# A change to a kernel

A Trainium2 kernel in raw Bass. Each change is traced through the code before it is run; then its result is given, and at the end why.

## The inputs

From the reference program:

~~~python
kernel_name = 'mk_adaln_d4_jaxref_r8_b0dc43'
~~~

The reference program's inputs, by name, type and shape:

~~~text
L0_attn_x: float32 [16, 256, 128]
L0_attn_w_qkv: float32 [128, 384]
L0_attn_w_out: float32 [128, 128]
L0_attn_bandha_gate: float32 [16, 8]
L0_ffn_gate_w: float32 [64, 128]
L0_ffn_gate_bias: float32 [64]
L0_ffn_w_gate: float32 [64, 128, 64]
L0_ffn_w_up: float32 [64, 128, 64]
L0_ffn_w_down: float32 [64, 64, 128]
L0_c: float32 [16, 128]
L0_wmod: float32 [128, 768]
L1_attn_Wq: float32 [128, 256]
L1_attn_Wk: float32 [128, 256]
L1_attn_Wv: float32 [128, 256]
L1_attn_Wo: float32 [256, 128]
L1_attn_lambda_q1: float32 [16, 8]
L1_attn_lambda_k1: float32 [16, 8]
L1_attn_lambda_q2: float32 [16, 8]
L1_attn_lambda_k2: float32 [16, 8]
L1_attn_rms_scale: float32 [16]
L1_ffn_Wfc_s: float32 [128, 512]
L1_ffn_bfc_s: float32 [512]
L1_ffn_Wproj_s: float32 [512, 128]
L1_ffn_bproj_s: float32 [128]
L1_ffn_Wr: float32 [128, 8]
L1_ffn_Wfc: float32 [8, 128, 512]
L1_ffn_bfc: float32 [8, 512]
L1_ffn_Wproj: float32 [8, 512, 128]
L1_ffn_bproj: float32 [8, 128]
L1_c: float32 [16, 128]
L1_wmod: float32 [128, 768]
L2_attn_Wq: float32 [128, 128]
L2_attn_bq: float32 [128]
L2_attn_Wk: float32 [8, 128]
L2_attn_Wv: float32 [8, 128]
L2_attn_bv: float32 [8]
L2_attn_Wo: float32 [128, 128]
L2_attn_bo: float32 [128]
L2_ffn_g1: float32 [128]
L2_ffn_g2: float32 [128]
L2_ffn_wq: float32 [128, 128]
L2_ffn_wk: float32 [128, 32]
L2_ffn_wv: float32 [128, 32]
L2_ffn_wo: float32 [128, 128]
L2_ffn_gate: float32 [128, 4]
L2_ffn_w1: float32 [4, 128, 384]
L2_ffn_w2: float32 [4, 384, 128]
L2_ffn_w3: float32 [4, 128, 384]
L2_c: float32 [16, 128]
L2_wmod: float32 [128, 768]
L3_attn_ln1_w: float32 [128]
L3_attn_ln1_b: float32 [128]
L3_attn_wq: float32 [128, 128]
L3_attn_bq: float32 [128]
L3_attn_wk: float32 [128, 128]
L3_attn_bk: float32 [128]
L3_attn_wv: float32 [128, 128]
L3_attn_bv: float32 [128]
L3_attn_wo: float32 [128, 128]
L3_attn_bo: float32 [128]
L3_attn_ln2_w: float32 [128]
L3_attn_ln2_b: float32 [128]
L3_attn_fc_w: float32 [128, 512]
L3_attn_fc_b: float32 [512]
L3_attn_proj_w: float32 [512, 128]
L3_attn_proj_b: float32 [128]
L3_ffn_w_router: float32 [8, 128]
L3_ffn_w1: float32 [8, 128, 176]
L3_ffn_w2: float32 [8, 176, 128]
L3_ffn_w3: float32 [8, 128, 176]
L3_c: float32 [16, 128]
L3_wmod: float32 [128, 768]
~~~

## The kernel

This version passes the check below. Parts that the changes do not touch are left out, as marked.

~~~python
from contextlib import ExitStack
import numpy as np
import concourse.bass as bass
from concourse import mybir
P = 128
F32 = mybir.dt.float32
BF16 = mybir.dt.bfloat16
ALU = mybir.AluOpType
ACT = mybir.ActivationFunctionType
AX = mybir.AxisListType.X
NB, T, D = 16, 256, 128
NTOK = NB * T
# ... lines 13 to 54 left out
        self.nc, self.ctx, self.ins = nc, ctx, ins
# ... lines 56 to 60 left out
        self.HT = self.sb("HT", [P, NTOK])
# ... lines 62 to 64 left out
        self.ONES = self.sb("ONES", [P, P])
        self.counts = {k: 0 for k in ("in", "act", "step", "run", "pos", "val", "t", "hi", "res", "mid", "lo", "z", "tm")}
        self.bank = [ctx.enter_context(nc.psum_tensor(f"bank{i}", [P, 512], F32)) for i in range(8)]
        self.ID = self.CST[:, C_ID:C_ID + P]
        self.MEAN = self.CST[:, C_MEAN:C_MEAN + P]
    def sb(self, name, shape, dt=F32, ctx=None):
        return (ctx or self.ctx).enter_context(self.nc.sbuf_tensor(name, shape, dt))
    def sem(self, name):
        if name not in self.sems:
            self.sems[name] = self.ctx.enter_context(self.nc.semaphore(name))
        return self.sems[name]
def start_phase(c, x_in):
    nc, b = c.nc, c.bank
    G = 4
    NG = NTOK // (G * P)
    with ExitStack() as ctx:
# ... lines 81 to 83 left out
        SG = c.sb("SGm", [P, 4, 2, NB], ctx=ctx)
# ... lines 85 to 144 left out
def end_phase(c, out):
    nc, b = c.nc, c.bank
    G = 4
    NG = NTOK // (G * P)
# ... lines 149 to 175 left out
        self.sem, self.base, self.per = sem, 0, 1
    def value(self, b, k=None):
        return b * self.per + (self.base + (self.per if k is None else k))
def after(eng, signal, b, k=None):
    value = signal.value(b, k)
    if not isinstance(value, int) or value > 0:
        eng.wait_ge(signal.sem, value)
def signals(c, **per):
    found = []
    for name, n in per.items():
        s = c.free.pop() if c.free else Signal(c.sem(name))
        s.per = n
        found.append(s)
    return found
def close(c, found, n=NB):
    for s in found:
        s.base += n * s.per
    c.free.extend(reversed(found))
def attention_phase(c, cfg):
    nc, bank = c.nc, c.bank
    NH, HK, HV, VW = cfg["NH"], cfg["HK"], cfg["HV"], cfg["VW"]
# ... lines 197 to 205 left out
    HG = NH // 2
# ... lines 207 to 212 left out
    S_BANK, V_BANK = (bank[0], bank[1], bank[5]), bank[4]
# ... lines 214 to 220 left out
    LEAD = cfg["lead"]
    with ExitStack() as ctx:
        sb = lambda name, shape, dt=F32: c.sb(cfg["name"] + name, shape, dt, ctx)
        QH = sb("QH", [KROWS, LEAD, NH, T], BF16)
        KH = sb("KH", [KROWS, LEAD, HK, T], BF16)
# ... lines 226 to 235 left out
        M2 = sb("M2", [HG, 2, 2, T], BF16)
        ZR = sb("ZR", [NH, T], BF16)
        GO = sb("GO", [1, 2])
        QC, KC = sb("QC", [P, T], BF16), sb("KC", [P, T], BF16)
        CTS = sb("CTS", [P, 2, T])
        RC = sb("RC", [P, 2, 4 * PK])
        CX = sb("CX", [P, LEAD, 2, cfg["CW"] // VW, VW])
        CTT = sb("CTT", [P, R2, T])
        TMP = sb("TMP", [P, T])
        WQ = sb("WQ", [P, (2 if rope else 1) * R * P])
        WK = sb("WK", [P, (2 if rope else 1) * (R * P if HK > 1 else HD)])
        WV = sb("WV", [P, SV * VW])
        WO = sb("WO", [P, R2, D])
        COL = sb("COL", [P, 4])
        if cfg.get("bv"):
            BV = sb("BV", [P, SV * VW])
        if cfg.get("gate"):
            HM, OH, SG, SGM, GATE = sb("HM", [P, P]), sb("OH", [P, T]), sb("SG", [P, 1]), sb("SGM", [P, P]), sb("GATE", [P, T])
# ... lines 254 to 259 left out
        w_in, zeroed, vx_ones, sg_ready, sgm_ready, gate_mm, gate_ready, ls_ready, le_ready, lam_ready = (
# ... lines 261 to 264 left out
        S = signals(c, mean_ready=int(centered), xc_ready=int(centered), sq_ready=1, var_ready=1, ve_ready=1, rs_ready=1, dg_ready=1, bc_ready=1,
# ... lines 266 to 279 left out
        loads = [(WQ[:, :], cfg["wq"]), (WK[:, :], cfg["wk"]), (WV[:, :], cfg["wv"]),
# ... lines 281 to 296 left out
        has = lambda stage, t: not isinstance(t, int) or 0 <= t + stage < NB
        tok = lambda b: slice(b * T, (b + 1) * T) if isinstance(b, int) else bass.ds(b * T, T)
        one = lambda b: slice(b, b + 1) if isinstance(b, int) else bass.ds(b, 1)
        LOOPED = (NB - 1 - LEAD) // LEAD * LEAD
        def steps(eng, step):
            for t in range(-LEAD, 1):
                step(t, t % LEAD)
            with eng.Fori(0, LOOPED // LEAD) as i:
                for k in range(1, LEAD + 1):
                    step(i * LEAD + k, k % LEAD)
            for t in range(LOOPED + 1, NB + 1):
                step(t, t % LEAD)
# ... lines 309 to 357 left out
            def step(t, m):
                if isinstance(t, int) and t <= 0 and has(LEAD - 1, t):
                    sp.wait_ge(zeroed, 2)
                    sp.wait_ge(rows_ready, 4 * (t + LEAD - 1) + 2)
                if has(LEAD - 1, t):
                    b, j = t + LEAD - 1, (m + LEAD - 1) % LEAD
                    for r in range(R):
                        after(sp, st_ready, b - LEAD)
                        heads = slice(16 * r, 16 * r + 16)
                        kheads = slice(16 * r, 16 * r + min(HK, 16))
                        group = lambda n: slice(HD * n, HD * n + HD)
                        first_q, first_k = (0, 2, 4), (0, 1, 3)
                        for a, ready, sent in ((0, hi_ready, high_sent[r]), (1, mid_ready, mid_sent[r]), (2, lo_ready, parts_sent[r])):
                            after(sp, ready, b, r + 1)
                            if r == a == 0:
                                for z in range(2):
                                    sp.dma_start(QH[MAX0 + z:MAX0 + z + 1, j, :, :], ZR[:, :]).then_inc(parts_sent[0].sem, 16)
                            sp.dma_start(QH[group(first_q[a]), j, heads, :], SPL[:, r, a, 0, :]).then_inc(sent.sem, 16)
                            sp.dma_start(KH[group(first_k[a]), j, kheads, :], SPL[0:KR, r, a, 1, :]).then_inc(sent.sem, 16)
                        for a, sent in ((0, high_sent[r]), (1, mid_sent[r])):
                            after(sp, sent, b)
                            for n, pair in enumerate(PAIRS):
                                if pair[0] == a and n != first_q[a]:
                                    sp.dma_start(QH[group(n), j, heads, :], QH[group(first_q[a]), j, heads, :]).then_inc(parts_sent[r].sem, 16)
                                if pair[1] == a and n != first_k[a]:
                                    sp.dma_start(KH[group(n), j, kheads, :], KH[group(first_k[a]), j, kheads, :]).then_inc(parts_sent[r].sem, 16)
# ... lines 384 to 500 left out
        def _(pe):
# ... lines 502 to 561 left out
            def step(t, m):
                for h in range(NH):
# ... lines 564 to 613 left out
                    if has(-1, t):
                        b = t - 1
                        if h == L_CTT:
# ... lines 617 to 621 left out
                            for n in range(2):
                                for r in range(R2):
                                    src = CX[:, (m - 1) % LEAD, n, :, :].rearrange("p h d -> p (h d)")[:, r * P:(r + 1) * P]
# ... lines 625 to 644 left out
        def _(v):
            def fill(j, parts):
                if j == 0:
                    v.wait_ge(rows_in, 32)
                for part in parts:
                    rows = (slice(32, 64), slice(64, KROWS))[part // 2]
                    dst, src, n = ((QH, QC, NH), (KH, KC, HK))[part % 2]
# ... lines 652 to 796 left out
def tok(b, n=T):
    return slice(b * n, (b + 1) * n) if isinstance(b, int) else bass.ds(b * n, n)
def one(b):
    return slice(b, b + 1) if isinstance(b, int) else bass.ds(b, 1)
def norm_phase(c, cfg, NT, LG=None, prefetch=()):
    nc, bank, SRC, centered = c.nc, c.bank, cfg["nsrc"], cfg["ncentered"]
    E = cfg.get("E", 0) if LG is not None else 0
    with ExitStack() as ctx:
        sb = lambda name, shape, dt=F32: c.sb(cfg["name"] + "n" + name, shape, dt, ctx)
# ... lines 806 to 808 left out
        COL, WR = sb("COL", [P, 2]), sb("WR", [P, max(E, 1)])
        S = signals(c, n_mean=int(centered), n_xc=int(centered), n_sq=1, n_var=1, n_ve=1, n_rs=1, n_dg=1, n_bc=1, n_xn=1,
                    n_h=1, n_copied=1, n_logits=int(E > 0), n_lg=int(E > 0))
        mean, xc, sq, var, ve, rs, dg, bc, xn, hr, copied, logits, lg = S
        w_in = c.sem(cfg["name"] + "n_w_in")
        loads = ([(COL[:, 0:1], cfg["ngain"])] if cfg.get("ngain") else []) \
            + ([(COL[:, 1:2], cfg["nshift"])] if cfg.get("nshift") else []) + ([(WR[:, :], cfg["wr"])] if E else [])
        has = lambda stage, t: not isinstance(t, int) or 0 <= t + stage < NB
        def steps(eng, step):
            for t in range(8):
                step(t, t % 4)
            with eng.Fori(0, 2) as i:
                for k in range(8, 12):
                    step(i * 4 + k, k % 4)
            for t in range(16, NB + 4):
                step(t, t % 4)
# ... lines 825 to 839 left out
            def step(t, m):
                busy(2)
                if has(0, t) and centered:
                    after(pe, xc, t - 2)
                    pe.matmul(bank[m % 2][:, 0:T], c.MEAN, SRC[:, tok(t)], start=True, stop=True).then_inc(mean.sem, 1)
                if has(-3, t):
                    b, d = t - 3, (m - 3) % 2
                    after(pe, dg, b)
                    after(pe, xn, b - 2)
                    for n in range(2):
                        mm = pe.matmul(bank[4 + d][:, n * P:(n + 1) * P], c.ONES[:, :], DG[:, d, n, :], start=True, stop=True)
                    mm.then_inc(bc.sem, 1)
                busy(2)
                if has(-1, t):
                    d = (m - 1) % 2
                    after(pe, sq, t - 1)
                    after(pe, ve, t - 3)
                    for n in range(2):
                        mm = pe.matmul(bank[2 + d][:, n:n + 1], SQ[:, d, n * P:(n + 1) * P], c.MEAN[:, 0:1], start=True, stop=True)
                    mm.then_inc(var.sem, 1)
                busy(2)
                if E and has(-4, t):
                    b = t - 4
                    after(pe, hr, b)
                    after(pe, lg, b - 1)
                    for n in range(2):
                        mm = pe.matmul(bank[6][:, n * E:(n + 1) * E], H[:, m % 4, n * P:(n + 1) * P], WR[:, :],
                                       start=True, stop=True)
                    mm.then_inc(logits.sem, 1)
# ... lines 869 to 871 left out
            def step(t, m):
                if has(-1, t):
                    d = (m - 1) % 2
                    after(pool, ve, t - 1)
                    after(pool, dg, t - 3)
                    nc.gpsimd.tensor_tensor(RS[:, d, :], VE[:, d, :], c.HALF[:, 0:2], ALU.pow).then_inc(rs.sem, 1)
# ... lines 878 to 880 left out
            def step(t, m):
                if has(0, t):
                    if centered:
                        after(act, xc, t)
                    after(act, var, t - 2)
                    nc.scalar.activation(SQ[:, m % 2, :], XC[:, m, :] if centered else SRC[:, tok(t)], ACT.Square).then_inc(sq.sem, 1)
                if has(-4, t):
                    after(act, hr, t - 4)
                    nc.scalar.copy(NT[:, tok(t - 4)], H[:, m % 4, :]).then_inc(copied.sem, 1)
# ... lines 890 to 935 left out
NT_TILES = NTOK // P
def combine_phase(c, cfg, LG, CB3, CBF):
    nc, bank, E, name = c.nc, c.bank, cfg["E"], cfg["name"]
    N = NT_TILES
    G = 8
    with ExitStack() as ctx:
        sb = lambda nm, shape, dt=F32: c.sb(name + "c" + nm, shape, dt, ctx)
# ... lines 943 to 945 left out
        KEY = sb("KEY", [P, N, GG])
        RK, SELG, CMP = sb("RK", [P, N, GG]), sb("SELG", [P, N, GG]), sb("CMP", [P, N, GG, GG])
# ... lines 948 to 951 left out
        if E == 64:
            SFC, BIAS, M8 = sb("SFC", [P, N, E]), sb("BIAS", [P, E]), sb("M8", [P, N, 8])
            T1, SEL = sb("T1", [P, N, E]), sb("SEL", [P, N, E])
            M1, M2, CNT, GB = (sb(nm, [P, N, 8]) for nm in ("M1", "M2", "CNT", "GB"))
# ... lines 956 to 962 left out
        loads = [(BIAS[:, :], "rbias")] if E == 64 else []
# ... lines 964 to 971 left out
        def _(act):
# ... lines 973 to 977 left out
            for k in range(NK + 1):
# ... lines 979 to 987 left out
                if k >= 1:
# ... lines 989 to 994 left out
                    nc.scalar.copy(CB3[32:32 + EP, pl, t], TM[0:EP, k % 2, :]).then_inc(r_mid, 1)
# ... lines 996 to 1015 left out
        def _(v):
            count = [b0["step"]]
            def then(ins):
                count[0] += 1
                ins.then_inc(r_step, 1)
# ... lines 1021 to 1029 left out
            if loads:
                v.wait_ge(r_in, b0["in"] + 16 * len(loads))
# ... lines 1032 to 1106 left out
def experts_phase(c, cfg, NT, W1, W3, W2, CB3, CBF, w_in, nw):
    nc, bank, name = c.nc, c.bank, cfg["name"]
    NCH, sel, glu, fn = cfg["NCH"], cfg["sel"], cfg["glu"], cfg["fn"]
    F = 512
    NI = NTOK // F
    new = [s is not None and (m == 0 or sel[m - 1] != s) for m, s in enumerate(sel)]
    NBC = sum(new)
    kth = [sum(new[:m + 1]) - 1 for m in range(NCH)]
    gated = [s is not None for s in sel]
    NGT = sum(gated)
# ... lines 1117 to 1120 left out
    with ExitStack() as ctx:
        sb = lambda nm, shape, dt=F32: c.sb(name + "e" + nm, shape, dt, ctx)
        SG, HS, T1 = sb("SG", [P, 2, F]), sb("HS", [P, 4, F]), sb("T1", [P, F])
        SELB = sb("SELB", [P, max(NBC, 1), P], BF16)
        COL, FB, BPJ, TMP = sb("COL", [P, 1]), sb("FB", [P, NCH]), sb("BPJ", [8, P]), sb("TMP", [P, T])
# ... lines 1126 to 1131 left out
        S = signals(c, e_g=NCH, e_u=NCH * int(glu), e_act=NCH, e_bc=NBC, e_t1=NCH * int(glu), e_hs=NGT, e_dn=NCH,
# ... lines 1133 to 1139 left out
        def steps(eng, step):
            for i in range(2):
                step(i, i)
            with eng.Fori(0, (NI - 2) // 2) as k:
                for j in range(2):
                    step(k * 2 + (2 + j), j)
        block = ctx.enter_context(nc.Block())
        @block.sync
        def _(sp):
            for dst, src in small:
                sp.dma_start(dst, c.ins[src]).then_inc(s_in, 16)
        @block.gpsimd
        def _(pool):
            if NBC:
                nc.gpsimd.dma_start(SELB[:, :, :].rearrange("p k x -> p (k x)"), c.ins[cfg["selector"]]).then_inc(sel_in, 16)
            if cfg.get("rows"):
# ... lines 1156 to 1160 left out
                pool.wait_ge(rows_out, 16 * 2 * NT_TILES)
        @block.tensor
        def _(pe):
            pe.wait_ge(w_in, 16 * nw)
# ... lines 1165 to 1184 left out
            def down(i, j, m):
# ... lines 1186 to 1193 left out
                if m == NCH - 1 and CBF is not None:
                    pe.matmul(bank[6 + j][:, :], BPJ[:, :], CBF[:, tok(i, F)], start=False, stop=True).then_inc(y_ready.sem, 1)
            def step(i, j):
                for m in range(NCH):
                    up(i, j, m)
                    if m >= 2:
                        down(i, j, m - 2)
                    elif not isinstance(i, int) or i > 0:
                        down(i - 1, 1 - j, NCH - 2 + m)
# ... lines 1203 to 1206 left out
        def _(act):
            act.wait_ge(s_in, 16 * len(small))
            def step(i, j):
                for m in range(NCH):
                    q = (j * NCH + m) % 2
                    after(act, g_ready, i, m + 1)
                    if glu:
                        after(act, t1_ready, i, m - 1)
                    elif gated[m]:
                        after(act, hs_ready, i - 1 if m == 0 else i, gi[(m - 1) % NCH])
                    if not gated[m]:
                        slot_used(act, i, m)
                    dst = HS[:, m % 4, :] if not gated[m] else SG[:, q, :]
                    nc.scalar.activation(dst, bank[q][:, :], fn, bias=FB[:, m:m + 1] if cfg.get("hbias") else 0.0)\
                        .then_inc(act_done.sem, 1)
            steps(act, step)
        @block.vector
        def _(v):
            v.wait_ge(s_in, 16 * len(small))
            def finish(i, j):
                after(v, y_ready if CBF is not None else dn_done, i)
                for n in range(2):
                    b = i * 2 + n
                    y = bank[6 + j][:, n * T:(n + 1) * T]
                    g = c.MOD[:, l, cfg["gmod"], one(b)]
                    if cfg.get("ybias") or cfg.get("plus"):
                        after(v, y_used, i, n)
                        if cfg.get("plus"):
                            v.scalar_tensor_tensor(TMP[:, :], y, COL[:, 0:1], c.HT[:, tok(b)], ALU.add, ALU.add).then_inc(y_tmp.sem, 1)
                        else:
                            v.tensor_scalar(TMP[:, :], y, COL[:, 0:1], None, ALU.add).then_inc(y_tmp.sem, 1)
                        after(v, y_tmp, i, n + 1)
                        y = TMP[:, :]
                    v.scalar_tensor_tensor(c.XT[:, tok(b)], y, g, c.XT[:, tok(b)], ALU.mult, ALU.add).then_inc(y_used.sem, 1)
            def step(i, j):
                for m in range(NCH):
                    q = (j * NCH + m) % 2
                    if m == 2 and (not isinstance(i, int) or i > 0):
                        finish(i - 1, 1 - j)
                    if not gated[m]:
                        continue
                    after(v, act_done, i, m + 1)
                    a = SG[:, q, :]
                    if glu:
                        after(v, u_ready, i, m + 1)
                        after(v, hs_ready, i, gi[m])
                        v.tensor_tensor(T1[:, :], a, bank[2 + q][:, :], ALU.mult).then_inc(t1_ready.sem, 1)
                        after(v, t1_ready, i, m + 1)
                        a = T1[:, :]
                    after(v, bc_ready, i, kth[m] + 1)
                    slot_used(v, i, m)
                    v.tensor_tensor(HS[:, m % 4, :], a, bank[4 + (j * NBC + kth[m]) % 2][:, :], ALU.mult).then_inc(hs_ready.sem, 1)
# ... lines 1259 to 1390 stand in the diff
        NCH, E = cfg["NCH"], cfg.get("E")
        NT = sb("NT", [P, NTOK])
        W1, W2 = sb("W1", [P, NCH * P]), sb("W2", [P, NCH, P])
        W3 = sb("W3", [P, NCH * P]) if cfg["glu"] else None
        w_in = c.sem(cfg["name"] + "w_in")
        loads = [(W1[:, :], cfg["w1"], w_in), (W2[:, :, :].rearrange("p m d -> p (m d)"), cfg["w2"], w_in)]
        if cfg["glu"]:
            loads.append((W3[:, :], cfg["w3"], w_in))
        CB3 = sb("CB3", [P, 2 if E == 64 else 1, NTOK], BF16) if E else None
        CBF = sb("CBF", [8, NTOK]) if cfg.get("ebias") else None
        with ExitStack() as inner:
            LG = c.sb(cfg["name"] + "LG", [P, NT_TILES, E], F32, inner) if E else None
# ... lines 1403 to 1406 left out
def sparse_ffn(c, cfg):
    nc, bank = c.nc, c.bank
    E, N, CAP = 64, NT_TILES, cfg["CAP"]
    G, NQ, AHEAD = 8, 16, 8
    ROW, DUMMY = D + E, P
    NC4 = N // 4
    with ExitStack() as outer:
# ... lines 1414 to 1416 left out
        w_in = c.sem("s_w_in")
# ... lines 1418 to 1420 left out
        NT = c.HT
        with ExitStack() as ctx:
            sb = lambda nm, shape, dt=F32: c.sb("r" + nm, shape, dt, ctx)
            LG = sb("LG", [P, N, E])
# ... lines 1425 to 1428 left out
            BIAS, M8 = sb("BIAS", [P, E]), sb("M8", [P, N, 8])
            M1, M2, CNT, GB, KEY, RK, SELG = (sb(nm, [P, N, 8]) for nm in ("M1", "M2", "CNT", "GB", "KEY", "RK", "SELG"))
# ... lines 1431 to 1442 left out
            S = signals(c, s_r_in=48, s_zeroed=4, s_zero_out=64, s_xw_out=64, s_pb=1, s_x_turned=8, s_x_copied=8, s_sel=1, s_run=N - 1,
# ... lines 1444 to 1451 left out
            def _(sp):
                sp.dma_start(BIAS[:, :], c.ins["rbias"]).then_inc(r_in.sem, 16)
                sp.dma_start(TAB[:, :], c.ins["slots"]).then_inc(r_in.sem, 16)
                sp.dma_start(DG[:, :, :].rearrange("p n e -> p (n e)").bitcast(F32), c.ins["tiles"]).then_inc(r_in.sem, 16)
                after(sp, zeroed, 0, 1)
                for a in range(2):
                    sp.dma_start(ACC[a].rearrange("(p n) d -> p n d", p=P),
                                 ZT[:, :].unsqueeze(1).to_broadcast([P, N + 1, D])).then_inc(zero_out.sem, 16)
# ... lines 1460 to 1474 left out
            def _(act):
                nc.scalar.activation(PB[:, :, :], LG[:, :, :], ACT.Sigmoid).then_inc(pb_ready.sem, 1)
                for g in range(8):
                    after(act, x_turned, 0, g + 1)
                    nc.scalar.copy(XTM[:, 4 * g:4 * g + 4, 0:D], bank[g % 2][:, :].rearrange("p (n d) -> p n d", n=4)).then_inc(x_copied.sem, 1)
# ... lines 1480 to 1508 left out
            def _(v):
                count = [0]
                def then(ins):
                    count[0] += 1
                    ins.then_inc(step_done.sem, 1)
# ... lines 1514 to 1569 left out
                for k in range(4):
                    part = slice(k * NC4, (k + 1) * NC4)
# ... lines 1572 to 1592 left out
                v.tensor_tensor(LH, TS[:, :, :].unsqueeze(2).to_broadcast([P, 8, 8, 16]),
                                TAB[:, 8:16].unsqueeze(1).unsqueeze(3).to_broadcast([P, 8, 8, 16]), ALU.mult).then_inc(lh_ready.sem, 1)
# ... lines 1595 to 1599 left out
        with ExitStack() as ctx:
# ... lines 1601 to 1611 left out
            def _(pool):
                def gather(e):
                    q = e // 4
                    nc.gpsimd.indirect_dma_start(XG[:, q % AHEAD, e % 4, :], None, XW[:, :], bass.IndirectOffsetOnAxis(IDX[:, e:e + 1], 0),
                                                 bounds_check=DUMMY + NTOK - 1, oob_is_err=True).then_inc(rows_in[q % AHEAD], 16)
                def scatter(e):
                    if e >= 2:
                        pool.wait_ge(added[e % 2], 16 * (e // 2))
                    nc.gpsimd.indirect_dma_start(ACC[e % 2][:, :], bass.IndirectOffsetOnAxis(IDX[:, e:e + 1], 0), Y[:, e // 4 % 4, e % 4, :], None,
                                                 bounds_check=DUMMY + NTOK - 1, oob_is_err=True, compute_op=ALU.add).then_inc(added[e % 2], 16)
# ... lines 1622 to 1630 left out
            def _(pe):
                pe.wait_ge(w_in, 32)
# ... lines 1633 to 1690 left out
            def _(v):
# ... lines 1692 to 1718 left out
                def update(g):
                    after(v, sum_turned, 0, g + 1)
                    for n in range(2):
                        b = 2 * g + n
                        v.scalar_tensor_tensor(c.XT[:, tok(b)], bank[g % 2][:, n * T:(n + 1) * T], c.MOD[:, l, cfg["gmod"], one(b)], c.XT[:, tok(b)],
                                               ALU.mult, ALU.add).then_inc(x_updated.sem, 1)
# ... lines 1725 to 1741 left out
def routed_ffn(c, cfg):
    nc, bank = c.nc, c.bank
    E, N, G, TILE = 8, NT_TILES, 8, 2 * P
    TILES = 2 * NTOK // TILE + E
    ROW, DUMMY, RING = D + 2, P, 8
    NCH = 36
    l = cfg["layer"]
    NT = c.HT
    I32 = mybir.dt.int32
    with ExitStack() as outer:
        ob = lambda nm, shape, dt=F32: c.sb("g" + nm, shape, dt, outer)
        W1, W2 = ob("W1", [P, 4 * P]), ob("W2", [P, NCH, P])
        w_in, rows_out, sums_zero = c.sem("g_w_in"), c.sem("g_rows_out"), c.sem("g_sums_zero")
# ... lines 1755 to 1761 left out
        with ExitStack() as ctx:
            sb = lambda nm, shape, dt=F32: c.sb("u" + nm, shape, dt, ctx)
            LG = sb("LG", [P, N, E])
            norm_phase(c, cfg, NT, LG, [(W1[:, :], "w1_1s", w_in), (W2[:, :, :].rearrange("p m d -> p (m d)"), cfg["w2"], w_in)])
            PB, KEY, W = sb("PB", [P, N, E]), sb("KEY", [P, N, E]), sb("W", [P, N, E])
            RK, SELG, CMP = sb("RK", [P, N, E]), sb("SELG", [P, N, E]), sb("CMP", [P, N, E, E])
# ... lines 1768 to 1775 left out
            S = signals(c, g_tab=16, g_zeroed=3, g_zero_out=16 * 5, g_shifted=1, g_exp=1, g_turned=8, g_copied=8, g_sel=1, g_pos=1, g_w=1,
# ... lines 1777 to 1801 left out
            def _(act):
                after(act, shifted, 0, 1)
                nc.scalar.activation(PB[:, :, :], PB[:, :, :], ACT.Exp).then_inc(exp_done.sem, 1)
                for g in range(8):
# ... lines 1806 to 1808 left out
                    nc.scalar.copy(XTM[:, 1, 4 * g:4 * g + 4, 0:D], rows).then_inc(x_copied.sem, 1)
                for g in range(8):
                    after(act, w_turned, 0, g + 1)
                    nc.scalar.copy(CBF[0:E, tok(g, 512)], bank[2 + g % 2][0:E, :]).then_inc(w_copied.sem, 1)
# ... lines 1813 to 1833 left out
            def _(v):
                count = [0]
                def then(ins):
                    count[0] += 1
                    ins.then_inc(step_done.sem, 1)
# ... lines 1839 to 1896 left out
        experts_phase(c, dict(cfg, name="f1", NCH=4, sel=[None] * 4, glu=False, hbias="hb1s", rows=(XTM, SLOT, XS, rows_out)),
                      NT, W1, None, W2[:, 32:36, :], None, CBF, w_in, 2)
        with ExitStack() as ctx:
# ... lines 1900 to 1912 left out
            def _(sp):
                sp.dma_start(FB[:, :], c.ins["hb1r"]).then_inc(b_in.sem, 16)
# ... lines 1915 to 1929 left out
            def _(pool):
                pool.wait_ge(sums_zero, 16 * 4)
                for j in range(TILES):
                    after(pool, y_copied, 0, j + 1)
                    for a in range(2):
                        if j:
                            pool.wait_ge(added[a], ADDED0 + 16 * j)
                        nc.gpsimd.indirect_dma_start(ACC[a][:, :], bass.IndirectOffsetOnAxis(ID2[:, j % 4, a:a + 1], 0), Y[:, j % 4, a, :], None,
                                                     bounds_check=DUMMY + NTOK - 1, oob_is_err=True, compute_op=ALU.add).then_inc(added[a], 16)
# ... lines 1939 to 1994 left out
            def _(v):
# ... lines 1996 to 2014 left out
                def update(g):
                    after(v, sum_turned, 0, g + 1)
                    for n in range(2):
                        b = 2 * g + n
                        v.scalar_tensor_tensor(c.XT[:, tok(b)], bank[g % 2][:, n * T:(n + 1) * T], c.MOD[:, l, cfg["gmod"], one(b)], c.XT[:, tok(b)],
                                               ALU.mult, ALU.add).then_inc(x_updated.sem, 1)
# ... lines 2021 to 2030 left out
def build(nc, ins, out):
    with ExitStack() as ctx:
# ... lines 2033 to 2037 left out
        hnorm = dict(nsrc=c.HT, ncentered=True, neps=1e-5)
        rms = dict(nsrc=c.HT, ncentered=False, neps=1.1920928955078125e-07)
        attention_phase(c, dict(ln, name="a0", lead=4, first_score=-11, score_slots=16, nmq=(-3, 8), layer=0, NH=16, HK=16, HV=16, VW=8, CW=128, causal=True,
                                gate="gate0", wq="wq0", wk="wk0", wv="wv0", wo="wo0", src=c.XT, dst=c.XT))
        sparse_ffn(c, dict(xnorm, name="f0", layer=0, nmod=3, gmod=5, wr="wr0", E=64, CAP=128, w2="w2_0"))
        attention_phase(c, dict(ln, name="a1", lead=3, first_score=0, score_slots=28, nmq=(16, 28), layer=1, NH=32, HK=32, HV=16, VW=16, CW=256, causal=True, diff=True,
                                cscale="cscale", wq="wq1", wk="wk1", wv="wv1", wo="wo1", src=c.XT, dst=c.XT))
        routed_ffn(c, dict(xnorm, name="f1", layer=1, nmod=3, gmod=5, wr="wr1", E=8, fn=ACT.Gelu_apprx_tanh,
                           w1="w1_1", w2="w2_1", ybias="yb1", ebias="eb1"))
        attention_phase(c, dict(ln, name="a2", lead=3, first_score=0, score_slots=13, nmq=(8, 13), layer=2, NH=16, HK=1, HV=1, VW=8, CW=128, causal=False,
                                bq="bq2", bv="bv2", bo="bo2", wq="wq2", wk="wk2", wv="wv2", wo="wo2", src=c.XT, dst=c.XT))
        norm_phase(c, dict(xnorm, name="h2", layer=2, nmod=3), c.HT)
        attention_phase(c, dict(name="a4", lead=4, first_score=-11, score_slots=16, nmq=(-3, 8), layer=2, centered=False, eps=rms["neps"], NH=16, HK=16, HV=4, VW=8, CW=128,
                                causal=True, rope=True, plain=True, gain="g1", wq="wq4", wk="wk4", wv="wv4", wo="wo4",
                                src=c.HT, dst=c.HT))
        ffn(c, dict(rms, name="f2", layer=2, gmod=5, ngain="g2", wr="wr2", E=4, renorm=True, NCH=12,
                    sel=[m // 3 for m in range(12)], glu=True, fn=ACT.Silu, w1="w1_2", w3="w3_2", w2="w2_2",
                    selector="sel2", plus=True))
# ... lines 2056 to 2063 stand in the diff
                    sel=list(range(11)), glu=True, fn=ACT.Silu, w1="w1_3", w3="w3_3", w2="w2_3", selector="sel3"))
        end_phase(c, out)
def layout(x):
    f = lambda a: np.ascontiguousarray(np.asarray(a))
    heads = lambda w, n: f(w.reshape(-1, n // 16, 16, HD).transpose(0, 1, 3, 2).reshape(w.shape[0], -1))
    col = lambda a: f(np.asarray(a).reshape(-1, 1))
    i = {"consts": constants(), "x": f(x["L0_attn_x"]), "zero": np.zeros((P, 1), np.float32)}
    for l in range(4):
# ... lines 2072 to 2089 left out
    for n, key in enumerate(("q1", "k1", "q2", "k2")):
        i[f"lam{n}"] = f(np.broadcast_to(x[f"L1_attn_lambda_{key}"].reshape(1, -1), (P, 128)))
    i["cscale"] = col(np.tile(x["L1_attn_rms_scale"], 8))
    i["wq2"], i["wk2"], i["wv2"], i["wo2"] = heads(x["L2_attn_Wq"].T, 16), f(x["L2_attn_Wk"].T), f(np.tile(x["L2_attn_Wv"].T, 2)), f(x["L2_attn_Wo"].T)
    i["bq2"] = col(x["L2_attn_bq"].reshape(16, 8).T)
    i["bv2"] = f(np.broadcast_to(np.tile(x["L2_attn_bv"], 2), (P, 16)))
    i["bo2"] = col(x["L2_attn_bo"])
    swap = lambda w: w.reshape(D, -1, 2, HD // 2)[:, :, ::-1].reshape(w.shape)
    wq, wk = x["L2_ffn_wq"], np.repeat(x["L2_ffn_wk"].reshape(D, 4, HD), 4, axis=1).reshape(D, -1)
    i["wq4"] = f(np.concatenate([heads(wq, 16), heads(swap(wq), 16)], 1))
# ... lines 2100 to 2107 stand in the diff
    down = lambda w: f(w.reshape(-1, P, D).transpose(1, 0, 2).reshape(P, -1))
    chunks = lambda b: f(b.reshape(-1, P).T)
    i["w13_0"], i["w2_0"] = up(np.concatenate([x["L0_ffn_w_gate"], x["L0_ffn_w_up"]], 2)), down(x["L0_ffn_w_down"])
    i["slots"], i["tiles"] = slot_tables(), bits16(np.broadcast_to(np.repeat(np.arange(NT_TILES), 64), (P, NT_TILES * 64)))
    i["wr0"], i["rbias"] = f(x["L0_ffn_gate_w"].T), f(np.broadcast_to(x["L0_ffn_gate_bias"], (P, 64)))
    i["w1_1"], i["w1_1s"] = up(x["L1_ffn_Wfc"]), f(x["L1_ffn_Wfc_s"])
    i["w2_1"] = f(np.concatenate([down(x["L1_ffn_Wproj"]), down(x["L1_ffn_Wproj_s"])], 1))
    i["hb1r"], i["hb1s"] = chunks(x["L1_ffn_bfc"]), chunks(x["L1_ffn_bfc_s"])
    p = np.arange(P, dtype=np.float32)[:, None]
    i["tiles8"] = f(np.concatenate([P + p * NT_TILES + np.arange(NT_TILES)[None, :], np.broadcast_to(np.arange(40)[None, :], (P, 40)), p], 1).astype(np.float32))
    i["wr1"], i["yb1"], i["eb1"] = f(x["L1_ffn_Wr"]), col(x["L1_ffn_bproj_s"]), f(x["L1_ffn_bproj"])
    i["w1_2"], i["w3_2"], i["w2_2"], i["wr2"] = up(x["L2_ffn_w1"]), up(x["L2_ffn_w3"]), down(x["L2_ffn_w2"]), f(x["L2_ffn_gate"])
    i["w1_3"], i["w3_3"], i["w2_3"], i["wr3"] = up(x["L3_ffn_w1"]), up(x["L3_ffn_w3"]), down(x["L3_ffn_w2"]), f(x["L3_ffn_w_router"].T)
    i["w1_4"], i["w2_4"] = f(x["L3_attn_fc_w"]), down(x["L3_attn_proj_w"])
# ... lines 2122 to 2127 stand in the diff
    for k in range(8):
        s[:, k], s[:, 8 + k], s[:, 16 + k] = e == k, a == k, (e == k) * np.where(w, 1.0, 32.0)
    s[:, 24], s[:, 25], s[:, 26] = r + 1, r, 96 - r
    return s
def selector(E, width, n):
    s = np.zeros((P, n, P), np.float32)
    for m in range(n):
        for p in range(P):
            s[(m * P + p) // width % 32:P:32, m, p] = 1.0
    return s.reshape(P, -1)
def kernel(**inputs):
# ... lines 2139 to 2142 left out
    ins = {n: nc.dram_tensor(f"in_{n}", a.shape, mybir.dt.from_np(a.dtype), kind="ExternalInput").ap()
# ... lines 2144 to 2148 left out
~~~

## The check

Each version is built for the chip and then run in the instruction-level simulator with its race detector on. The run must end, and the outputs must be finite and agree with the reference within bounds. A version can fail by a data race, a semaphore race, a deadlock, NaN or inf, wrong values, a read of memory that it has not written, or a refusal by the build. The simulator fills memory that was never written with NaN and refuses most reads of bytes that still belong to an earlier tile.

## Change 1, to the kernel above

~~~diff
--- before.py
+++ after.py
@@ -1259,132 +1259,180 @@
             steps(v, step)
             finish(NI - 1, 1)
     close(c, S, NI)
-def linear_attention_phase(c, NT):
+def linear_attention_phase(c, NT, loaded):
     nc, bank = c.nc, c.bank
-    N = NT_TILES
+    F, NG, E = 512, NTOK // 512, 8
+    WQKV, WO, COLS, LIN, w_in = loaded
+    SAME_D, SAME_H, TO_E = LIN[:, 0:P], LIN[:, P:2 * P], lambda e: LIN[:, 2 * P + 7 - e:3 * P + 7 - e]
+    Q_BANK, K_BANK, V_BANK, KV_BANK, NUM_BANK, DEN_BANK, O_BANK = bank[0], bank[1], bank[2], bank[3:5], bank[5], bank[6], bank[7]
+    ON_POOL = (3, 6)
     with ExitStack() as ctx:
         sb = lambda nm, shape, dt=F32: c.sb("l" + nm, shape, dt, ctx)
-        WQKV, BIAS, WO, BO = sb("WQKV", [P, 384]), sb("BIAS", [1, 384]), sb("WO", [P, P]), sb("BO", [P, 1])
-        X, V, RL, EX, FQK = sb("X", [P, 2, P]), sb("V", [P, 2, P]), sb("RL", [P, 256]), sb("EX", [P, 256]), sb("F", [P, 2, 256])
-        M1, M2 = sb("M1", [P, 2, 8, 8, 16]), sb("M2", [P, 16, 8, 8])
-        KV, KS, NUM, DQ = sb("KV", [P, 8, 8]), sb("KS", [P, 8]), sb("NUM", [P, 16, 8]), sb("DQ", [P, 16, 8])
-        DN, RD, AT, ATT = sb("DN", [P, 16]), sb("RD", [P, 16]), sb("AT", [P, 2, P]), sb("ATT", [P, P])
-        w_in = c.sem("l_w_in")
-        S = signals(c, l_x=1, l_p=1, l_v=1, l_rl=1, l_ex=1, l_f=1, l_m1=1, l_kv=1, l_ks=1, l_m2=1, l_num=1,
-                    l_dq=1, l_dn=2, l_rd=1, l_at=1, l_t=1, l_att=1, l_o=1, l_y=1)
-        xr, pr, vr, rl, ex, fr, m1, kv, ks, m2, num, dq, dn, rd, at, tr, att, orr, yr = S
-        has = lambda stage, t: not isinstance(t, int) or 0 <= t + stage < N
-        def steps(eng, step):
-            for t in range(-2, 2):
-                step(t, t % 2)
-            with eng.Fori(0, (N - 4) // 2) as i:
-                for k in range(2, 4):
-                    step(i * 2 + k, k % 2)
-            for t in range(N - 2, N + 1):
-                step(t, t % 2)
-        loads = [(WQKV[:, :], "wqkv3"), (BIAS[:, :], "bqkv3"), (WO[:, :], "wo3"), (BO[:, :], "bo3")]
+        V, VB = sb("V", [P, 2, F]), sb("VB", [P, 2, E, F])
+        EX, RL, FQ, FK = sb("EX", [P, 2, F]), sb("RL", [P, 2, F]), sb("FQ", [P, 2, F]), sb("FK", [P, 2, F])
+        PD, NM, DQ, RD, AT = sb("PD", [P, 4, F]), sb("NM", [P, 3, F]), sb("DQ", [P, F]), sb("RD", [P, F]), sb("AT", [P, F])
+        S = signals(c, l_q=1, l_k=1, l_v=1, l_vc=1, l_vb=16 * 8, l_ex=2, l_rl=2, l_f=2, l_pv=E - len(ON_POOL), l_pp=len(ON_POOL), l_kv=E,
+                    l_ks=1, l_dq=1, l_den=1, l_rd=4, l_n=E, l_num=E, l_at=1, l_o=1, l_y=1, l_de=1)
+        qr, kr, vr, vc, vb, ex, rl, fr, pv, pp, kv, ks, dq, den, rd, nr, num, at, orr, yr, de = S
+        made_by = lambda e: (pp, sum(n in ON_POOL for n in range(e + 1))) if e in ON_POOL else (pv, sum(n not in ON_POOL for n in range(e + 1)))
         block = ctx.enter_context(nc.Block())
         @block.sync
         def _(sp):
-            for dst, src in loads:
-                sp.dma_start(dst, c.ins[src]).then_inc(w_in, 16)
+            for g in range(NG):
+                after(sp, vc, g)
+                after(sp, pv, g - 2)
+                after(sp, pp, g - 2)
+                for d in range(8):
+                    sp.dma_start(VB[d:P:8, g % 2, :, :], V[:, g % 2, :]).then_inc(vb.sem, 16)
         @block.scalar
         def _(act):
-            def step(t, p):
-                if has(1, t):
-                    after(act, pr, t + 1)
-                    after(act, fr, t)
-                    qk = bank[1 - p][:, 0:256]
-                    nc.scalar.activation(EX[:, :], qk, ACT.Exp).then_inc(ex.sem, 1)
-                    nc.scalar.activation(RL[:, :], qk, ACT.Relu).then_inc(rl.sem, 1)
-                    after(act, m1, t - 1)
-                    nc.scalar.copy(V[:, 1 - p, :], bank[1 - p][:, 256:384]).then_inc(vr.sem, 1)
-                if has(-1, t):
-                    after(act, tr, t - 1)
-                    after(act, orr, t - 2)
-                    nc.scalar.copy(ATT[:, :], bank[2][:, 0:P]).then_inc(att.sem, 1)
-                if has(2, t):
-                    b, j = t + 2, p
-                    after(act, pr, b - 2)
-                    nc.scalar.copy(X[:, j, :], NT[:, tok(b, P)]).then_inc(xr.sem, 1)
-            steps(act, step)
+            act.wait_ge(w_in, 16 * 4)
+            for g in range(NG):
+                after(act, vr, g)
+                after(act, vb, g - 2)
+                nc.scalar.activation(V[:, g % 2, :], V_BANK[:, :], ACT.Identity, bias=COLS[:, 2:3]).then_inc(vc.sem, 1)
+                for n, (ready, src) in enumerate(((kr, K_BANK), (qr, Q_BANK))):
+                    after(act, ready, g)
+                    after(act, fr, g - 1, n + 1)
+                    nc.scalar.activation(EX[:, n, :], src[:, :], ACT.Exp, bias=COLS[:, 1 - n:2 - n]).then_inc(ex.sem, 1)
+                    nc.scalar.activation(RL[:, n, :], src[:, :], ACT.Relu, bias=COLS[:, 1 - n:2 - n]).then_inc(rl.sem, 1)
         @block.tensor
         def _(pe):
-            pe.wait_ge(w_in, 16 * len(loads))
-            def step(t, p):
-                if has(-1, t):
-                    b, j = t - 1, 1 - p
-                    after(pe, at, b)
-                    after(pe, att, b - 1)
-                    pe.transpose(bank[2][:, 0:P], AT[:, j, :], c.ID).then_inc(tr.sem, 1)
-                    after(pe, att, b)
-                    after(pe, yr, b - 1)
-                    pe.matmul(bank[3][:, 0:P], WO[:, :], ATT[:, :], start=True, stop=True).then_inc(orr.sem, 1)
-                if has(2, t):
-                    b, j = t + 2, p
-                    after(pe, xr, b)
-                    after(pe, vr, b - 2)
-                    pe.matmul(bank[j][:, 0:384], c.ONES[0:1, :], BIAS[:, :], start=True, stop=False)
-                    pe.matmul(bank[j][:, 0:384], X[:, j, :], WQKV[:, :], start=False, stop=True).then_inc(pr.sem, 1)
-            steps(pe, step)
+            pe.wait_ge(w_in, 16 * 4)
+            def project(g, ready, out, n):
+                if g >= NG:
+                    return
+                after(pe, (rl, rl, vc)[n], g - 1, (2, 1, 1)[n])
+                pe.matmul(out[:, :], WQKV[:, n * P:(n + 1) * P], NT[:, tok(g, F)], start=True, stop=True).then_inc(ready.sem, 1)
+            def spread(g, e):
+                after(pe, made_by(e)[0], g, made_by(e)[1])
+                if e >= 2:
+                    after(pe, nr, g, e - 1)
+                else:
+                    after(pe, nr, g - 1, e + 7)
+                pe.matmul(KV_BANK[e % 2][:, :], SAME_D, PD[:, e % 4, :], start=True, stop=True).then_inc(kv.sem, 1)
+            def gather(g, e):
+                after(pe, nr, g, e + 1)
+                if e == 0:
+                    after(pe, at, g - 1)
+                pe.matmul(NUM_BANK[:, :], TO_E(e), NM[:, e % 3, :], start=(e == 0), stop=(e == E - 1)).then_inc(num.sem, 1)
+            def finish(g):
+                after(pe, at, g)
+                after(pe, yr, g - 1)
+                pe.matmul(O_BANK[:, :], WO[:, :], AT[:, :], start=True, stop=True).then_inc(orr.sem, 1)
+            project(0, vr, V_BANK, 2)
+            project(0, kr, K_BANK, 1)
+            project(0, qr, Q_BANK, 0)
+            for g in range(NG):
+                after(pe, fr, g, 1)
+                after(pe, rd, g - 1)
+                pe.matmul(DEN_BANK[:, :], SAME_D, FK[:, g % 2, :], start=True, stop=True).then_inc(ks.sem, 1)
+                spread(g, 0)
+                project(g + 1, vr, V_BANK, 2)
+                spread(g, 1)
+                if g:
+                    finish(g - 1)
+                gather(g, 0)
+                spread(g, 2)
+                after(pe, dq, g)
+                pe.matmul(DEN_BANK[:, :], SAME_H, DQ[:, :], start=True, stop=True).then_inc(den.sem, 1)
+                gather(g, 1)
+                spread(g, 3)
+                project(g + 1, kr, K_BANK, 1)
+                gather(g, 2)
+                spread(g, 4)
+                project(g + 1, qr, Q_BANK, 0)
+                for e in range(3, E - 2):
+                    gather(g, e)
+                    spread(g, e + 2)
+                gather(g, E - 2)
+                gather(g, E - 1)
+            finish(NG - 1)
+        def product(eng, g, e):
+            if e == 0:
+                after(eng, vb, g)
+            if e in (0, ON_POOL[0]):
+                after(eng, fr, g, 1)
+            if e in (ON_POOL[0],):
+                after(eng, vb, g)
+            if e >= 4:
+                after(eng, kv, g, e - 3)
+            else:
+                after(eng, kv, g - 1, e + 5)
+            eng.tensor_tensor(PD[:, e % 4, :], VB[:, g % 2, e, :], FK[:, g % 2, :], ALU.mult).then_inc(made_by(e)[0].sem, 1)
         @block.gpsimd
         def _(pool):
-            def step(t, p):
-                if has(1, t):
-                    b, j = t + 1, 1 - p
-                    fk = FQK[:, j, P:2 * P].rearrange("p (h d) -> p d h", d=8).unsqueeze(2).to_broadcast([P, 8, 8, 16])
-                    vv = V[:, j, :].rearrange("p (h e) -> p e h", e=8).unsqueeze(1).to_broadcast([P, 8, 8, 16])
-                    after(pool, vr, b)
-                    after(pool, fr, b)
-                    after(pool, kv, b - 2)
-                    nc.gpsimd.tensor_tensor(M1[:, j, :, :, :], fk, vv, ALU.mult).then_inc(m1.sem, 1)
-            steps(pool, step)
+            for g in range(NG):
+                for e in ON_POOL:
+                    product(nc.gpsimd, g, e)
         @block.vector
         def _(v):
-            v.wait_ge(w_in, 16 * len(loads))
-            def step(t, p):
-                if has(1, t):
-                    b, j = t + 1, 1 - p
-                    after(v, rl, b)
-                    after(v, m1, b - 2)
-                    after(v, m2, b - 2)
-                    v.scalar_tensor_tensor(FQK[:, j, :], EX[:, :], 1.0, RL[:, :], ALU.min, ALU.add).then_inc(fr.sem, 1)
-                if has(0, t):
-                    after(v, m1, t)
-                    after(v, m2, t - 1)
-                    v.tensor_reduce(KV[:, :, :], M1[:, p, :, :, :], AX, ALU.add).then_inc(kv.sem, 1)
-                    after(v, dq, t - 1)
-                    v.tensor_reduce(KS[:, :], FQK[:, p, P:2 * P].rearrange("p (h d) -> p d h", d=8), AX, ALU.add).then_inc(ks.sem, 1)
-                if has(0, t):
-                    fq = FQK[:, p, 0:P].rearrange("p (h d) -> p h d", d=8).unsqueeze(2).to_broadcast([P, 16, 8, 8])
-                    kve = KV[:, :, :].rearrange("p d e -> p e d").unsqueeze(1).to_broadcast([P, 16, 8, 8])
-                    after(v, ks, t)
-                    v.tensor_tensor(DQ[:, :, :], FQK[:, p, 0:P].rearrange("p (h d) -> p h d", d=8),
-                                    KS[:, :].unsqueeze(1).to_broadcast([P, 16, 8]), ALU.mult).then_inc(dq.sem, 1)
-                    after(v, kv, t)
-                    after(v, num, t - 1)
-                    v.tensor_tensor(M2[:, :, :, :], fq, kve, ALU.mult).then_inc(m2.sem, 1)
-                    after(v, dq, t)
-                    v.tensor_reduce(DN[:, :], DQ[:, :, :], AX, ALU.add).then_inc(dn.sem, 1)
-                    after(v, m2, t)
-                    v.tensor_reduce(NUM[:, :, :], M2[:, :, :, :], AX, ALU.add).then_inc(num.sem, 1)
-                    after(v, dn, t, 1)
-                    v.tensor_scalar(DN[:, :], DN[:, :], 1e-6, None, ALU.add).then_inc(dn.sem, 1)
-                    after(v, dn, t)
-                    v.reciprocal(RD[:, :], DN[:, :]).then_inc(rd.sem, 1)
-                if has(-1, t):
-                    b = t - 1
-                    after(v, orr, b)
-                    v.scalar_tensor_tensor(c.HT[:, tok(b, P)], bank[3][:, 0:P], BO[:, 0:1], c.HT[:, tok(b, P)], ALU.add, ALU.add)\
-                        .then_inc(yr.sem, 1)
-                if has(0, t):
-                    after(v, num, t)
-                    after(v, rd, t)
-                    after(v, tr, t - 2)
-                    v.tensor_tensor(AT[:, p, :].rearrange("p (h e) -> p h e", h=16), NUM[:, :, :],
-                                    RD[:, :].unsqueeze(2).to_broadcast([P, 16, 8]), ALU.mult).then_inc(at.sem, 1)
-            steps(v, step)
-    close(c, S, N)
+            v.wait_ge(w_in, 16 * 4)
+            def feature(g, n):
+                if g >= NG:
+                    return
+                after(v, rl, g, n + 1)
+                if n == 0:
+                    after(v, ks, g - 2)
+                    after(v, pp, g - 2)
+                v.scalar_tensor_tensor((FK, FQ)[n][:, g % 2, :], EX[:, n, :], 1.0, RL[:, n, :], ALU.min, ALU.add).then_inc(fr.sem, 1)
+            def times_q(g, e):
+                after(v, kv, g, e + 1)
+                if e >= 3:
+                    after(v, num, g, e - 2)
+                else:
+                    after(v, num, g - 1, e + 6)
+                v.tensor_tensor(NM[:, e % 3, :], KV_BANK[e % 2][:, :], FQ[:, g % 2, :], ALU.mult).then_inc(nr.sem, 1)
+            def denominator(g, n):
+                part = slice(n * P, (n + 1) * P)
+                if n == 0:
+                    after(v, den, g)
+                    after(v, at, g - 1)
+                    v.tensor_scalar(DQ[:, :], DEN_BANK[:, :], 1e-6, None, ALU.add).then_inc(de.sem, 1)
+                    after(v, de, g)
+                v.reciprocal(RD[:, part], DQ[:, part]).then_inc(rd.sem, 1)
+            def divide(g):
+                after(v, num, g)
+                after(v, rd, g)
+                after(v, orr, g - 1)
+                v.tensor_tensor(AT[:, :], NUM_BANK[:, :], RD[:, :], ALU.mult).then_inc(at.sem, 1)
+            def update(g):
+                after(v, orr, g)
+                v.scalar_tensor_tensor(c.HT[:, tok(g, F)], O_BANK[:, :], COLS[:, 3:4], c.HT[:, tok(g, F)], ALU.add, ALU.add).then_inc(yr.sem, 1)
+            feature(0, 0)
+            feature(0, 1)
+            for g in range(NG):
+                product(v, g, 0)
+                product(v, g, 1)
+                if g:
+                    divide(g - 1)
+                after(v, ks, g)
+                after(v, fr, g, 2)
+                after(v, rd, g - 1)
+                v.tensor_tensor(DQ[:, :], DEN_BANK[:, :], FQ[:, g % 2, :], ALU.mult).then_inc(dq.sem, 1)
+                times_q(g, 0)
+                product(v, g, 2)
+                times_q(g, 1)
+                if g:
+                    update(g - 1)
+                times_q(g, 2)
+                denominator(g, 0)
+                product(v, g, 4)
+                times_q(g, 3)
+                denominator(g, 1)
+                product(v, g, 5)
+                times_q(g, 4)
+                feature(g + 1, 0)
+                times_q(g, 5)
+                denominator(g, 2)
+                product(v, g, 7)
+                times_q(g, 6)
+                feature(g + 1, 1)
+                denominator(g, 3)
+                times_q(g, 7)
+            divide(NG - 1)
+            update(NG - 1)
+    close(c, S, NG)
 def ffn(c, cfg):
     with ExitStack() as ctx:
         sb = lambda nm, shape, dt=F32: c.sb(cfg["name"] + nm, shape, dt, ctx)
@@ -2056,8 +2104,12 @@
         norm_phase(c, dict(xnorm, name="h3", layer=3, nmod=0), c.HT)
         with ExitStack() as part:
             NT = c.sb("NT3", [P, NTOK], F32, part)
-            norm_phase(c, dict(hnorm, name="i3", ngain="ln1w", nshift="ln1b"), NT)
-            linear_attention_phase(c, NT)
+            WQKV, WO = c.sb("lWQKV", [P, 3 * P], F32, part), c.sb("lWO", [P, P], F32, part)
+            COLS, LIN = c.sb("lCOLS", [P, 4], F32, part), c.sb("lLIN", [P, 3 * P + 7], F32, part)
+            lin_in = c.sem("l_w_in")
+            norm_phase(c, dict(hnorm, name="i3", ngain="ln1w", nshift="ln1b"), NT, None,
+                       [(WQKV[:, :], "wqkv3", lin_in), (WO[:, :], "wo3", lin_in), (COLS[:, :], "lcols", lin_in), (LIN[:, :], "lin", lin_in)])
+            linear_attention_phase(c, NT, (WQKV, WO, COLS, LIN, lin_in))
         ffn(c, dict(hnorm, name="f4", layer=3, gmod=2, ngain="ln2w", nshift="ln2b", NCH=4, sel=[None] * 4, glu=False,
                     fn=ACT.Gelu, w1="w1_4", w2="w2_4", hbias="hb4", ybias="yb4", plus=True))
         ffn(c, dict(xnorm, name="f3", layer=3, nmod=3, gmod=5, wr="wr3", E=8, renorm=False, NCH=11,
@@ -2100,8 +2152,8 @@
     i["wk4"] = f(np.concatenate([heads(wk, 16), heads(swap(wk), 16)], 1))
     i["wv4"], i["wo4"], i["g1"], i["g2"] = f(np.repeat(x["L2_ffn_wv"].reshape(D, 4, 1, HD), 2, axis=2).reshape(D, -1)), f(x["L2_ffn_wo"]), col(x["L2_ffn_g1"]), col(x["L2_ffn_g2"])
     i["wqkv3"] = f(np.concatenate([x[f"L3_attn_w{k}"] for k in "qkv"], 1))
-    i["bqkv3"] = f(np.concatenate([x[f"L3_attn_b{k}"] for k in "qkv"]).reshape(1, -1))
-    i["wo3"], i["bo3"] = f(x["L3_attn_wo"]), col(x["L3_attn_bo"])
+    i["lcols"] = f(np.stack([x[f"L3_attn_b{k}"] for k in "qkvo"], 1))
+    i["wo3"], i["lin"] = f(x["L3_attn_wo"]), linear_tables()
     for n in ("ln1", "ln2"):
         i[n + "w"], i[n + "b"] = col(x[f"L3_attn_{n}_w"]), col(x[f"L3_attn_{n}_b"])
     up = lambda w: f(w.transpose(1, 0, 2).reshape(D, -1))
@@ -2122,6 +2174,10 @@
     i["hb4"], i["yb4"] = chunks(x["L3_attn_fc_b"]), col(x["L3_attn_proj_b"])
     i["sel2"], i["sel3"] = selector(4, 128, 4), selector(8, 176, 11)
     return i
+def linear_tables():
+    r, x = np.arange(P), np.arange(P + 7)
+    return np.concatenate([r[:, None] % 8 == r[None, :] % 8, r[:, None] // 8 == r[None, :] // 8,
+                           x[None, :] == r[:, None] // 8 * 8 + 7], 1).astype(np.float32)
 def slot_tables():
     s, r = np.zeros((P, 28), np.float32), np.arange(P)
     w, a, e = r // 64, r // 8 % 8, r % 8
~~~

### Trace

1. Hunks in order.
 - `linear_attention_phase` goes from token-major tiles (32 trips) to feature-major groups: `F, NG, E = 512, NTOK // 512, 8`, so NG = 8. New buffers are V, VB, EX, RL, FQ, FK, PD, NM, DQ, RD and AT, with all eight banks and 21 signals.
 - `build` allocates WQKV, WO, COLS and LIN in `part` and loads them through the `prefetch` of `norm_phase` on `l_w_in`.
 - `layout` replaces `bqkv3`/`bo3` by `lcols` and `lin`; `linear_tables` is new.

2. Inputs. `lin` has 128 + 128 + 135 = 391 columns; LIN is `3 * P + 7` = 391. `lcols` stacks q, k, v, o into [128, 4]. The prefetch triples have the form (dst, key, semaphore) that `routed_ffn` uses. Four loads give 64, and act, pe and v wait `16 * 4`. The body of the prefetch is left out. Pool and SP read no weight. This closes.

3. Mathematics. Row r = 8h+d. `VB[d:P:8, g % 2, :, :]` takes 16 partitions × 8 × 512, filled from V's 128 × 512 in order, so partition 8h+d, slot e holds V row 8h+e. PD_e = v[h,e]·fk[h,d]. SAME_D sums rows of equal r % 8, giving KV[d,e] on every row with that d. Times FQ, then TO_E(e): column j of the slice is x = 7-e+j, equal to 8h+7 at j = 8h+e, so head h's sum lands in row 8h+e. Eight accumulating matmuls fill disjoint rows and add zeros elsewhere. SAME_D on FK gives the key sum, times FQ, SAME_H sums within a head, then +1e-6. These are the old KV, NUM and DN sums. Biases: n = 0 is K with `COLS[:, 1:2]`, n = 1 is Q with column 0, V uses column 2, the output column 3. All agree.

4. Is the VB copy legal? Its partition step is in dim 0; the later destination dims stay inside the row. The Trainium skill's DMA page warns about non-leading dims that step partitions, and neither side as written has one. Source and destination differ in shape but both hold 65,536 elements; the retained QH copy has the same form (8 rows × 16 × T from 128 × T). Low risk.

5. Can two groups' copies share semaphore vb ambiguously? The DMA page warns that two transfers in flight on one semaphore can fill each other's count. Group g's eight copies wait `after(sp, vc, g)`, vc(g) waits vr(g), and PE issues `project(g + 1, vr, ...)` after `spread(g, 0)`, which waits pv(g,1), whose product waited vb for 128(g+1). So group g+1 is issued only after all of group g has landed. Within a group every wait is for the full 128. Closed.

6. V and VB slots. ACT rewrites V[g%2] after vb(g-2). SP rewrites VB[g%2] after pv(g-2) = 6 products and pp(g-2) = 2. `made_by`: DVE e = 0,1,2,4,5,7 count 1..6; Pool e = 3,6 count 1,2. Both engines wait vb and fr at their first product. Closed.

7. PD, four slots. For e ≥ 4 the wait kv(g, e-3) means spreads 0..e-4 are done; e = 7 needs spread 3, count 4, given. For e < 4 the wait kv(g-1, e+5) covers spread e+4; e = 3 gives 8. Writes that change engine, slot 3 (Pool 3, DVE 7) and slot 2 (DVE 2, Pool 6), have the same waits. Closed.

8. NM, three slots. For e ≥ 3 num(g, e-2) is exact. For e < 3 the wait is num(g-1, e+6). Slot 0 was last read by gather 6, which needs count 7, but e = 0 asks for 6; e = 1 asks for 7 where gather 7 needs 8. Is this a race? In trip g ≥ 1, `divide(g - 1)` runs on DVE before `times_q(g, 0)` and waits `after(v, num, g)` with that g equal to g-1, the full 8. The weak count is covered.

9. KV banks. `spread(g, e)` with e ≥ 2 waits nr(g, e-1), so times_q e-2 has read the bank; e = 0 waits 7 (times_q 6, bank 3), e = 1 waits 8. times_q waits kv(g, e+1). Closed.

10. DEN bank and DQ. ks(g) waits rd(g-1) = 4, after the last DVE read. DVE forms DQ after ks, fr(g,2) and rd(g-1). The SAME_H matmul waits dq. `denominator(g, 0)` waits den, overwrites DQ, then waits de before the reciprocals; parts 1 to 3 follow that wait. RD is guarded by at(g-1). Same-engine read-after-write, which the VectorE page says is unsafe unaided, has waits here: fr, de, rd.

11. NUM, O, Q, K and V banks. gather 0 waits at(g-1); divide waits num and orr(g-1); finish waits at and yr(g-1); update waits orr. Projections wait vc, rl count 1 (K) or 2 (Q), matching ACT's order K then Q. ACT's Exp reads the bank before Relu and only rl is waited on; the PSUM page states that ScalarE's queue is strict FIFO. NUM has its own bank, so no second `start` clears NUM midway.

12. Features. EX and RL slot n wait fr(g-1, n+1). `feature(g+1, 0)` waits ks(g-1) and pp(g-1); DVE's own FK reads of g-1 precede, proved finished by `times_q(g-1, 7)` through kv and pv. FQ's readers of g-1 are finished by num(g-1).

13. Deadlock, g = 0. PE projects V, K, Q; ACT yields vc, rl 1, rl 2; DVE forms features, then products 0 and 1 after the copy. PE runs ks, spread 0, V of group 1, spread 1, then gather 0 wants nr 1. DVE does DQ on ks, then times_q 0 on kv 1. Spread 2 needs product 2, next on DVE. den needs dq, done. gather 1 needs times_q 1 on kv 2. Spread 3 needs Pool 3, whose kv(-1) wait is met. Spread 4 needs product 4, behind times_q 2 and den, both available. `feature(1, 0)` needs K of group 1, issued before gather 2. `times_q(0, 6)` needs spread 6, hence Pool 6 on kv 3 and nr 5. `feature(1, 1)` needs Q of group 1, issued before gather 3. No cycle.

14. g = 1 and the end. finish(0) wants at(0): divide(0) comes after products of group 1, which need vb(1), already issued. gather(1,0) needs DVE past divide; update(0) needs orr(0), issued before gather(1,0). Middle trips repeat this. At g = 7 the projections and features of group 8 return early; divide(7), finish(7), update(7) follow each other. Every signal totals 8 × its `per`, so `close(c, S, NG)` is right; vb totals 1024.

15. Operands and space. Pool's product reads only SBUF. Each DVE instruction has one PSUM tensor input. Matmul outputs are 512 fp32, one bank. New phase buffers are 72 KiB per partition, with NT3 16 KiB and about 4 KiB of weights; HT is 16 KiB. The sum with unprinted buffers cannot be formed, but nothing printed approaches 208 KiB.

16. Weighing. No fault found. The riskiest new access is the NM rewrite at e = 0 and 1, closed by `after(v, num, g)` inside `divide(g - 1)`. Next is the strided VB copy, serialised through `spread(g, 0)`. The forecast is a pass, with residual risk in the builder's handling of that copy.

Verdict before the run: it passes the check (chance of passing: 86 in 100).

### Result

The version passed the check.

## Why change 1 passed

A near version failed with a data race:

~~~text
RaceCondition: Single-core race (core 0)
READ(lFQ) without proper synchronization with prior op WRITE(lFQ) which is DVE instruction #4673, but this READ is only synchronized with DVE instructions through #4672.
Prior Instruction I-60804 : DVE TensorScalarPtr wait:S[mid_sent_1]>=330 out=[dt.float32@lFQ_set:[[1024, 128], [1, 512]]] in=[dt.float32@lEX_set+512:[[1024, 128], [1, 512]], 1, dt.float32@lRL_set+512:[[1024, 128], [1, 512]]] op0=AluOpType.min reverse0=False op1=AluOpType.add reverse1=False apply_transpose=False is_tensor_scalar_addr=False is_scalar_tensor_tensor=True is_tensor_tensor_scan=False negate_second_output=False  update:S[parts_sent_1]++1
[cut]
~~~

From that version to this one:

~~~diff
--- before.py
+++ after.py
@@ -1379,6 +1379,4 @@
             def times_q(g, e):
                 after(v, kv, g, e + 1)
-                if e == 0:
-                    after(v, fr, g, 2)
                 if e >= 3:
                     after(v, num, g, e - 2)
@@ -1410,4 +1408,5 @@
                     divide(g - 1)
                 after(v, ks, g)
+                after(v, fr, g, 2)
                 after(v, rd, g - 1)
                 v.tensor_tensor(DQ[:, :], DEN_BANK[:, :], FQ[:, g % 2, :], ALU.mult).then_inc(dq.sem, 1)
~~~

The place most easily broken is the first read of FQ on VectorE. `feature(0, 1)` writes `FQ[:, 0, :]`, and the `DQ` product in trip 0 reads it. At that point `product(v, 0, 0)` has waited only for `fr` count 1, the FK write. `after(v, ks, g)` rests on the same count, since PE waits `after(pe, fr, g, 1)` before that matmul. In trip 0 `if g:` skips `divide`, so no other printed wait covers count 2. `after(v, fr, g, 2)` before the `DQ` product does.

In the near version that wait stood in `times_q` at `e == 0`, after the `DQ` product had already read FQ. Its message names the FQ write as DVE #4673, reading EX at +512 (n = 1), with the reader synchronized only through #4672. The reader is likely the `DQ` product of trip 0, and #4672 likely `feature(0, 0)`; the message prints neither.

The deciding rule follows from the message, since only VectorE reads FQ: program order on VectorE does not count, a wait or an explicit drain must cover the writer. The VectorE page agrees that same-engine read-after-write is unsafe unaided, though it says one intervening DVE op removes its measured staleness, and two products intervene here. Chip behaviour of the near version is not run.

The trace in hindsight. The forecast was right. No step that bears on the verdict is false. One sentence of step 15 is too wide: a DVE instruction here has at most one PSUM tensor input, and `product`, `feature` and the reciprocals have none. Step 10 decided it: it lists "fr(g,2)" among the waits before DQ is formed and names `fr` as the same-engine protection, which is the line the near version misplaced. Step 16 ranked the NM rewrite as riskiest instead; step 8's count of it holds (6 asked where 7 is needed, 7 where 8 is needed, both covered by `divide(g - 1)`).

Step 2 rested on the left-out prefetch body, step 4 on a guess about the builder's handling of the VB copy, and step 15 on a space sum that could not be formed. The pass settles all three for build and simulator. Step 12 never checked that `feature` reads EX while waiting only on `rl`; the checker accepted that.

To carry over. When a per-phase signal counts two writes by one engine, check that the first reader of the second write waits for count 2 before it reads, above all in the first trip, where an `if g:` removes waits that cover later trips.
